# A change to a kernel

A Trainium2 kernel in raw Bass. Each change is traced through the code before it is run; then its result is given, and at the end why.

## The inputs

From the reference program:

~~~python
kernel_name = 'mk_prb_d1_jaxref_r4_b799e8'
~~~

The reference program's inputs, by name, type and shape:

~~~text
L0_attn_x: float32 [16, 1024, 256]
L0_attn_Wq: float32 [256, 256]
L0_attn_bq: float32 [256]
L0_attn_Wk: float32 [256, 256]
L0_attn_bk: float32 [256]
L0_attn_Wv: float32 [256, 256]
L0_attn_bv: float32 [256]
L0_attn_Wo: float32 [256, 256]
L0_attn_bo: float32 [256]
L0_attn_token_positions: int32 [512]
L0_ffn_W_fc: float32 [1024, 256]
L0_ffn_W_proj: float32 [256, 1024]
~~~

## The kernel

This version passes the check below. Parts that the changes do not touch are left out, as marked.

~~~python
from contextlib import ExitStack
import numpy as np
import concourse.bass as bass
from concourse import mybir
F32, F32R, BF16, I32 = mybir.dt.float32, mybir.dt.float32r, mybir.dt.bfloat16, mybir.dt.int32
ALU, ACT, AX = mybir.AluOpType, mybir.ActivationFunctionType, mybir.AxisListType
P = 128
B, S, D = 16, 1024, 256
H, DK, F = 16, 16, 1024
NF = DK // 2
THETA, LN_EPS, SCALE = 10000.0, 1e-5, 1.0 / DK ** 0.5
BETA, THRESHOLD, STEPS = 0.9, 1.0, 5
NT = S // P
G = 512
NG = S // G
KD = D // P
NFT = F // P
NTILE = H // 2
NQUAD = H // 4
VW = DK + 1
BOUND_HALF = 131 / 256
GAP_LIMIT = 64.0 / SCALE
MASKED = -1e30
UNITS = [(0, 0), (3, 0), (2, 0), (1, 0), (0, 1), (7, 1), (6, 1), (5, 1), (4, 1), (1, 1), (2, 1), (3, 1)]
assert sorted(UNITS) == [(kt, g) for kt in range(NT) for g in range(NG) if (g + 1) * G > kt * P]
NU = len(UNITS)
NUNIT = NQUAD * NU
GROUP_END = [n for n in range(NU) if n + 1 == NU or UNITS[n + 1][1] != UNITS[n][1]]
DIAG = [kt // (G // P) == g for kt, g in UNITS]
ND = sum(DIAG)
LAG = 2
NPB = 3
NSLOT = 2
def first_query(kt, g):
    return max(kt * P, g * G)
def width(n):
    kt, g = UNITS[n % NU]
    return (g + 1) * G - first_query(kt, g)
def diag_before(n):
    return n // NU * ND + sum(DIAG[:n % NU])
NFC = NG * NFT
FRONT = 4
MLP_END = NUNIT - 4
def mlp_halves():
    items = [item for i in range(FRONT, NFC) for item in ((0, i), (1, i - 1))] + [(1, NFC - 1)]
    halves = [(c, i, half) for c, i in items for half in range(2)]
    share = [width(n) + G // 2 if n < MLP_END else 0 for n in range(NUNIT + LAG)]
    total, done, steps, taken = sum(share), 0, [], 0
    for n in range(NUNIT + LAG):
        done += share[n]
        upto = len(halves) * done // total
        steps.append(halves[taken:upto])
        taken = upto
    return steps
def spike_thresholds():
    f = np.float32
    def count(y):
        mem, spikes = f(0), 0
        for _ in range(STEPS):
            reset = f(mem - f(THRESHOLD) > 0)
            mem = f(f(f(BETA) * mem + y) - reset * f(THRESHOLD))
            spikes += bool(mem - f(THRESHOLD) > 0)
        return spikes
# ... lines 64 to 72 left out
def layer_kernel(nc, x, wqk, bqk, wv, bv, wfc, wproj, wo, bo, tables, consts, selectors, out):
    edges = spike_thresholds()
    with ExitStack() as ctx:
        KB = 1024
        def here():
            return (nc.sbuf_base + 31) // 32 * 32
        arena_at = here()
        ctx.enter_context(nc.sbuf_tensor("arena", [P, 32 * KB // 4], F32))
        def shared(name, shape, dt, at):
            return nc.alloc_sbuf_tensor_at(name, shape, dt, offset=arena_at + at)
        def sb(name, shape, dt=F32):
            return ctx.enter_context(nc.sbuf_tensor(name, shape, dt))
# ... lines 85 to 137 left out
        recip_dram = nc.dram_tensor("recip_dram", [KD, H // KD, S], F32, kind="Internal").ap()
        pair = [ctx.enter_context(nc.psum_tensor(f"pair{i}", [P, 2, G], F32)) for i in range(4)]
# ... lines 140 to 142 left out
        QK_PAIR = (1, 3, 0, 1)
        v_bank = (pair[3][:, 0, :], pair[2][:, 1, :], pair[2][:, 0, :], pair[3][:, 1, :])
        def sem(name):
            return ctx.enter_context(nc.semaphore(name))
# ... lines 147 to 158 left out
        v_ps, v_copied, v_done = sem("v_ps"), sem("v_copied"), sem("v_done")
        wo_ps, out_done = sem("wo_ps"), sem("out_done")
        out_sent = [sem("out_sent0"), sem("out_sent1")]
        own_done = [sem("own_done0"), sem("own_done1")]
# ... lines 163 to 175 left out
        NMAX = H * NT
        STACK_DMAS = 3 * 2
        HALVES = mlp_halves()
        STEPS_ALL = range(NUNIT + LAG)
        CONTRACTED = {i: n for n in STEPS_ALL for c, i, half in HALVES[n] if c and half}
        XT_AT = {NUNIT - 1: 0, NUNIT: 1}
        Y_AT = {CONTRACTED[g * NFT + NFT - 1]: g for g in range(NG)}
        SPIKES_AT = {CONTRACTED[g * NFT + NFT - 1] + 2 * a + part: (g, a, range(3 * part, 3 * part + 3))
                     for g in range(NG) for a in range(2) for part in range(2)}
        assert max(SPIKES_AT) < NUNIT + LAG
        GROUP_ENDS = {q * NU + n + LAG: (q, g) for q in range(NQUAD) for g, n in enumerate(GROUP_END)}
        STATS_AT, ROOT_AT, XN_AT, BO_AT = 4, 21, 24, 6
        INVERT_AT, DIVIDE_AT = 2 * NU + LAG + 3, 2 * NU + LAG + 9
        stood = sem("stood")
        def alone(eng, s, value):
            eng.wait_ge(s, value)
            eng.sem_inc(stood, 1)
        block = ctx.enter_context(nc.Block())
        @block.sync
        def _(sp):
# ... lines 196 to 206 left out
            def load_x(b, last):
                alone(sp, norm_ps, last + 1)
                sp.dma_start(xn[:, :, :], x[b].rearrange("(t p) d -> p t d", p=P)).then_inc(x_in, 16)
            def load_resid(b):
                sp.dma_start(resid[:, :, :], x[b].rearrange("(t p) d -> p t d", p=P)).then_inc(resid_in, 16)
# ... lines 212 to 224 left out
            def store(b, banks):
                for n in banks:
                    alone(sp, out_done, b * 4 + n + 1)
                    sp.dma_start(out[b].rearrange("(t p) d -> p t d", p=P)[:, 2 * n:2 * n + 2, :],
                                 out_sb[n % 2][:, :, :]).then_inc(out_sent[n % 2], 16)
            def stored(b):
                for s in out_sent:
                    alone(sp, s, (b + 1) * 2 * 16)
            def load_shift(b):
                for n in range(2):
                    if n == 0:
                        sp.wait_ge(norm_used, b + 1)
                    else:
                        alone(sp, shift_in, (b * 2 + 1) * NG * 16)
                        sp.wait_ge(shift_done, b + 1)
                    for g in range(NG):
                        sp.dma_start(q_stack[6:P:64, :, g * G:(g + 1) * G].bitcast(F32),
                                     shift[g * H:(g + 1) * H, :].bitcast(F32)).then_inc(shift_in, 16)
# ... lines 243 to 276 left out
        def _(pool):
            def chained(ins):
                ins.then_inc(ln_step, 1)
# ... lines 280 to 283 left out
            LN_OPS = 5
# ... lines 285 to 298 left out
            def add_bo(b, t):
                if t == 0:
                    pool.wait_ge(resid_in, b * 16 + 16)
                pool.tensor_tensor(resid[:, t, :], resid[:, t, :], bo_sb[:, :], ALU.add).then_inc(xb_done, 1)
            def add_bv(b, tiles):
                for t in tiles:
                    if t % 2 == 0:
                        pool.wait_ge(v_copied, b * 4 + t // 2 + 1)
                    heads = v_sb[:, t, :, 0:DK]
                    pool.tensor_tensor(heads, heads, bv_sb[:, :].rearrange("p (h d) -> p h d", d=DK), ALU.add
                                       ).then_inc(v_done, 1)
            def rotary(b, last):
                for u in range(4):
                    pool.wait_ge(rot_done, b * 4 + u + 1)
                    pool.tensor_tensor(rot[u % 2][:, :, :], rot[u % 2][:, :, :], rot_b[u % 2][:, :, :], ALU.add
                                       ).then_inc(rot_sum, 1)
                    if u == 1:
                        if last is not None:
                            pool.wait_ge(numer_in[1], (last + 1) * 2 * 4 * 16)
                            pool.wait_ge(denom_in, (last + 1) * NQUAD * 16)
                        pool.wait_ge(plane_hi, b * 4 + 2)
                        q, k = (planes[i][:, 0, :, :].bitcast(F32) for i in range(2))
                        pool.tensor_tensor(own_qk[:, 0, :, :], q, k, ALU.mult).then_inc(own_done[0], 1)
            def widest_gap(b):
                alone(pool, gap_done, b + 1)
                pool.partition_all_reduce(gap_all[:, :], gap[:, :], NG * H, bass.bass_isa.ReduceOp.max
                                          ).then_inc(gap_max, 1)
            def h_low(b, i):
                if i >= 2:
                    pool.wait_ge(proj_done, b * NFC + i - 1)
                pool.wait_ge(h_hi_done, b * NFC + i + 1)
                pool.tensor_tensor(h_lo[i % 2][:, :], h_sq[:, :], h_hi[i % 2][:, :].bitcast(F32),
                                   ALU.subtract).then_inc(h_lo_done, 1)
            def mask(b, n):
                alone(pool, exp_done, (b * NUNIT + n) * 2 + 2)
                view = probs[n % NPB][:, :, 0:P]
                pool.affine_select(view, view, [[0, 4], [1, P]], ALU.is_ge, 0.0, base=0,
                                   channel_multiplier=-1).then_inc(mask_done, 1)
            def projection(b, last):
                rotary(b, last)
                add_bv(b, range(4))
                h_low(b, 0)
                h_low(b, 1)
                widest_gap(b)
                for i in range(2, FRONT):
                    h_low(b, i)
            def attention(b, more):
                for n in STEPS_ALL:
                    if n < NUNIT and DIAG[n % NU]:
                        mask(b, n)
                    for c, i, half in HALVES[n]:
                        if not c and half:
                            h_low(b, i)
                    if n < NT // 2:
                        add_bv(b, [NT // 2 + n])
                    if BO_AT <= n < BO_AT + NT:
                        add_bo(b, n - BO_AT)
                    if n == ROOT_AT and more:
                        root(b + 1)
            root(0)
            pool.wait_ge(bias_in, 16 * 2)
            projection(0, None)
            with pool.Fori(0, B - 1) as b:
                attention(b, True)
                projection(b + 1, b)
            attention(B - 1, False)
        @block.scalar
        def _(act):
            def high_xT(b, n):
                g, k = n // 2, n % 2
                act.wait_ge(xT_ps, b * 4 + n + 1)
                act.activation(xT_hi[:, k, g * G:(g + 1) * G], xT_bank[n], ACT.Copy).then_inc(xT_hi_done, 1)
            def high_qk(b, u):
                act.wait_ge(rot_sum, b * 4 + u + 1)
                if u >= 2:
                    act.wait_ge(stacked[u % 2], (b * 2 + 1) * STACK_DMAS * 16)
                    act.wait_ge(own_done[0], b + 1)
                act.activation(planes[u % 2][:, 0, :, :], rot[u % 2][:, :, :], ACT.Copy).then_inc(plane_hi, 1)
                act.activation(squares[:, u, :, :], rot[u % 2][:, :, :], ACT.Square).then_inc(sq_done, 1)
            def take_v(b, n):
                act.wait_ge(v_ps, b * 4 + n + 1)
                act.activation(v_sb[:, 2 * n:2 * n + 2, :, 0:DK], v_bank[n].rearrange(
                    "p (t h d) -> p t h d", t=2, d=DK), ACT.Copy).then_inc(v_copied, 1)
            def rectify(b, i):
                if i >= 1:
                    act.wait_ge(h_lo_done, b * NFC + i)
                act.wait_ge(fc_ps, b * NFC + i + 1)
                act.activation(h_sq[:, :], fc_bank, ACT.Relu).then_inc(relu_done, 1)
            def projection(b):
                high_xT(b, 2)
                high_xT(b, 3)
                high_qk(b, 0)
                high_qk(b, 1)
                for n in range(4):
                    take_v(b, n)
                high_qk(b, 2)
                rectify(b, 0)
                high_qk(b, 3)
                for i in range(1, FRONT):
                    rectify(b, i)
            def attention(b, more):
                for n in STEPS_ALL:
                    if n < NUNIT:
                        w = width(n)
                        if n >= NPB:
                            act.wait_ge(pv_done, b * NUNIT + n - NPB + 1)
                        for pr in range(2):
                            m = 2 * n + pr
                            act.wait_ge(scores_ps, b * 2 * NUNIT + m + 1)
                            act.activation(probs[n % NPB][:, 2 * pr:2 * pr + 2, 0:w], pair[m % NSLOT][:, :, 0:w],
                                           ACT.Exp, scale=SCALE).then_inc(exp_done, 1)
                    for c, i, half in HALVES[n]:
                        if not c and half:
                            rectify(b, i)
                    if more and n in XT_AT:
                        high_xT(b + 1, XT_AT[n])
            for n, (hi, whole) in enumerate(((wqk_hi, wqk_in), (wv_hi, wv_in), (wfc_hi, wfc_in), (wproj_hi, wproj_in))):
                act.wait_ge(w_in[n], 16)
                act.activation(hi[:, :, :], whole[:, :, :], ACT.Copy).then_inc(w_hi, 1)
                if n == 1:
                    for k in range(2):
                        high_xT(0, k)
            projection(0)
            with act.Fori(0, B - 1) as b:
                attention(b, True)
                projection(b + 1)
            attention(B - 1, False)
        @block.vector
        def _(dve):
            dve.memset(k_stack[:, :, :].bitcast(F32), 1.0).then_inc(cleared, 1)
            weights = ((wqk_hi, wqk_lo, wqk_in), (wv_hi, wv_lo, wv_in), (wfc_hi, wfc_lo, wfc_in),
                       (wproj_hi, wproj_lo, wproj_in))
            def low_weight(n):
                hi, lo, whole = weights[n]
                dve.wait_ge(w_hi, n + 1)
                dve.tensor_tensor(lo[:, :, :], whole[:, :, :], hi[:, :, :].bitcast(F32), ALU.subtract).then_inc(w_lo, 1)
            def small_constants():
                dve.wait_ge(consts_in, 16 * 3)
                dve.tensor_copy(sel[:, :], sel_in[:, :]
                                ).then_inc(consts_done, 1)
                dve.tensor_scalar(neg_bqk[:, :], bqk_sb[:, :], -1.0, None, ALU.mult).then_inc(consts_done, 1)
            def statistics(b, t):
                if t == 0:
                    dve.wait_ge(x_in, b * 16 + 16)
                dve.bn_stats(stats[:, t, :], xn[:, t, :]).then_inc(stats_done, 1)
            def variance(b):
                base = b * 6
                dve.wait_ge(stats_done, b * NT + NT)
                dve.tensor_tensor(mean_gap[:, :], stats[:, :, 1], stats[:, :, 4], ALU.subtract).then_inc(vec_step, 1)
                dve.tensor_tensor(mean[:, :], stats[:, :, 1], stats[:, :, 4], ALU.add).then_inc(vec_step, 1)
                dve.tensor_tensor(var[:, :], stats[:, :, 2], stats[:, :, 5], ALU.add).then_inc(vec_step, 1)
                dve.wait_ge(vec_step, base + 3)
                dve.tensor_tensor(mean_gap[:, :], mean_gap[:, :], mean_gap[:, :], ALU.mult).then_inc(vec_step, 1)
                dve.tensor_scalar(mean[:, :], mean[:, :], 0.5, None, ALU.mult).then_inc(vec_step, 1)
                dve.tensor_scalar(var[:, :], var[:, :], 1.0 / D, LN_EPS, ALU.mult, ALU.add).then_inc(vec_step, 1)
                dve.wait_ge(vec_step, base + 6)
                dve.scalar_tensor_tensor(var[:, :], mean_gap[:, :], 0.25, var[:, :], ALU.mult, ALU.add
                                         ).then_inc(var_done, 1)
            def normalise(b, t):
                dve.wait_ge(rstd_done, b + 1)
                dve.tensor_scalar(xn[:, t, :], xn[:, t, :], mean[:, t:t + 1], rstd[:, t:t + 1],
                                  ALU.subtract, ALU.mult).then_inc(xn_done, 1)
            def low_xT(b, n):
                g, k = n // 2, n % 2
                cols = slice(g * G, (g + 1) * G)
                dve.wait_ge(xT_hi_done, b * 4 + n + 1)
                dve.tensor_tensor(xT_lo[:, k, cols], xT_bank[n], xT_hi[:, k, cols].bitcast(F32),
                                  ALU.subtract).then_inc(xT_lo_done, 1)
            def rotate(b, u):
                g, is_k = u // 2, u % 2
                cos, sin = (table[:, n, g * G:(g + 1) * G] for n in range(2))
                even, odd = (pair[QK_PAIR[u]][:, eo, :] for eo in range(2))
                e_bias, o_bias = (bqk_sb[:, 2 * is_k + eo:2 * is_k + eo + 1] for eo in range(2))
                neg_o_bias = neg_bqk[:, 2 * is_k + 1:2 * is_k + 2]
                dve.wait_ge(qk_ps, b * 4 + u + 1)
                if u >= 2:
                    dve.wait_ge(rot_sum, b * 4 + u - 1)
                    dve.wait_ge(sq_done, b * 4 + u - 1)
                    dve.wait_ge(plane_lo, b * 4 + u - 1)
                part = rot[u % 2]
                dve.scalar_tensor_tensor(part[:, 0, :], even, e_bias, cos, ALU.add, ALU.mult)
                dve.scalar_tensor_tensor(part[:, 1, :], even, e_bias, sin, ALU.add, ALU.mult)
                dve.scalar_tensor_tensor(rot_b[u % 2][:, 0, :], odd, neg_o_bias, sin, ALU.subtract, ALU.mult, reverse0=True)
                dve.scalar_tensor_tensor(rot_b[u % 2][:, 1, :], odd, o_bias, cos, ALU.add, ALU.mult).then_inc(rot_done, 1)
            def own_product(b):
                dve.wait_ge(plane_hi, b * 4 + 4)
                q, k = (planes[i][:, 0, :, :].bitcast(F32) for i in range(2))
                dve.tensor_tensor(own_qk[:, 1, :, :], q, k, ALU.mult).then_inc(own_done[1], 1)
            def low_qk(b, u):
                dve.wait_ge(plane_hi, b * 4 + u + 1)
                dve.tensor_tensor(planes[u % 2][:, 1, :, :], rot[u % 2][:, :, :],
                                  planes[u % 2][:, 0, :, :].bitcast(F32), ALU.subtract).then_inc(plane_lo, 1)
            def invert(b, k):
                dve.wait_ge(denom_in, (b * NQUAD + 2 * k + 2) * 16)
                dve.reciprocal(denom[:, :], denom[:, :]).then_inc(recip_done, 1)
            def divide(b, k):
                dve.wait_ge(numer_in[k], (b + 1) * 2 * 4 * 16)
                dve.wait_ge(recip_in, (b * KD + k + 1) * 16)
                dve.tensor_tensor(attn[:, k, :], attn[:, k, :], recip_rows[:, :], ALU.mult).then_inc(attn_done, 1)
            def finish(b, banks):
                for n in banks:
                    if n >= 2:
                        dve.wait_ge(out_sent[n % 2], (b * 2 + 1) * 16)
                    dve.wait_ge(wo_ps, b * 4 + n + 1)
                    dve.tensor_tensor(out_sb[n % 2][:, :, :], pair[n // 2][:, n % 2, :].rearrange(
                        "p (t d) -> p t d", d=D), resid[:, 2 * n:2 * n + 2, :], ALU.add).then_inc(out_done, 1)
            def bound(b):
                dve.wait_ge(norm_ps, b + 1)
                dve.tensor_reduce(bound_max[:, :], norm_bank, AX.X, ALU.max).then_inc(bound_step, 1)
                dve.wait_ge(bound_step, b * 5 + 1)
                for part, to in ((1, q_gap), (2, k_max), (3, k_max1)):
                    dve.tensor_copy(to[:, :], bound_max[32 * part:32 * part + 32, :]).then_inc(bound_step, 1)
                dve.wait_ge(bound_step, b * 5 + 4)
                dve.tensor_tensor(k_max[:, :], k_max[:, :], k_max1[:, :], ALU.max).then_inc(bound_step, 1)
                dve.wait_ge(bound_step, b * 5 + 5)
                dve.scalar_tensor_tensor(gap[:, :], k_max[:, :], BOUND_HALF, q_gap[:, :], ALU.mult, ALU.add
                                         ).then_inc(gap_done, 1)
                dve.tensor_scalar(shift[:, :], norm_bank[0:32, :], k_max[:, 0:1], -BOUND_HALF, ALU.add, ALU.mult
                                  ).then_inc(norm_used, 1)
            def raise_flag(b):
                dve.wait_ge(gap_max, b + 1)
                dve.tensor_scalar(flag[:, :], gap_all[0:1, :], GAP_LIMIT, None, ALU.is_gt).then_inc(flag_done, 1)
            def exact_shift(b):
                flat = pair[0][:, :, :].rearrange("p a q -> p (a q)")
                dve.memset(row_max[:, :, :], 0.0).then_inc(max_step, 1)
                for m in range(NMAX):
                    h, qt = m // NT, m % NT
                    col = qt // (NT // NG) * H + (h % 2) * NTILE + h // 2
                    dve.wait_ge(max_ps, b * (NMAX + 1) + m + 1)
                    dve.tensor_tensor(flat[:, qt * P:(qt + 1) * P], flat[:, qt * P:(qt + 1) * P], causal, ALU.add
                                      ).then_inc(max_step, 1)
                    dve.wait_ge(max_step, b * (NMAX + 1) + m + 2)
                    dve.tensor_reduce(row_max[:, qt, col:col + 1], flat[:, 0:(qt + 1) * P], AX.X, ALU.max
                                      ).then_inc(max_done, 1)
                dve.wait_ge(max_ps, b * (NMAX + 1) + NMAX + 1)
                dve.tensor_tensor(shift[:, :], shift[:, :].bitcast(F32), pair[0][0:NG * H, 0, :], ALU.subtract
                                  ).then_inc(shift_done, 1)
            def settle_shift(b):
                alone(dve, flag_done, b + 1)
                loose = dve.value_load(flag[0:1, 0:1], min_val=0, max_val=1)
                with dve.If(loose > 0):
                    exact_shift(b)
                with dve.Else():
                    dve.sem_inc(max_done, NMAX)
                    dve.sem_inc(max_step, NMAX + 1)
                    dve.sem_inc(shift_done, 1)
            def activate_h(b, i):
                dve.wait_ge(relu_done, b * NFC + i + 1)
                dve.tensor_tensor(h_sq[:, :], h_sq[:, :], h_sq[:, :], ALU.mult).then_inc(sq_h, 1)
                if i >= 2:
                    dve.wait_ge(proj_done, b * NFC + i - 1)
                dve.wait_ge(sq_h, b * NFC + i + 1)
                dve.tensor_copy(h_hi[i % 2][:, :], h_sq[:, :]).then_inc(h_hi_done, 1)
            def spikes(b, g, a, stages):
                base = ((b * NG + g) * 2 + a) * STEPS
                y = y_sb[:, a, :]
                for s in stages:
                    if s == 0:
                        dve.wait_ge(y_copied, b * 4 + g * 2 + a + 1)
                        if g or a:
                            dve.wait_ge(resid_done, b * 4 + g * 2 + a)
                        dve.tensor_scalar(count[:, :], y, edges[s], None, ALU.is_gt).then_inc(spike_step, 1)
                    elif s < STEPS:
                        dve.wait_ge(spike_step, base + s)
                        dve.scalar_tensor_tensor(count[:, :], y, edges[s], count[:, :], ALU.is_gt, ALU.add
                                                 ).then_inc(spike_step, 1)
                    else:
                        dve.wait_ge(xb_done, b * NT + NT)
                        dve.wait_ge(spike_step, base + STEPS)
                        tiles = slice(4 * g + 2 * a, 4 * g + 2 * a + 2)
                        dve.scalar_tensor_tensor(
                            resid[:, tiles, :], count[:, :].rearrange("p (t d) -> p t d", d=D), 1.0 / STEPS,
                            resid[:, tiles, :], ALU.mult, ALU.add).then_inc(resid_done, 1)
            def take_y(b, g):
                dve.wait_ge(proj_done, b * NFC + (g + 1) * NFT)
                if g == 0:
                    dve.wait_ge(xb_done, b * NT + NT)
                else:
                    dve.wait_ge(attn_done, b * KD + 1)
                for a in range(2):
                    dve.tensor_copy(y_sb[:, a, :], proj_bank[:, a, :]).then_inc(y_copied, 1)
            def take_numer(b, quad, g):
                dve.wait_ge(pv_done, b * NUNIT + quad * NU + GROUP_END[g] + 1)
                if g == 0 and quad >= 1:
                    dve.wait_ge(numer_in[(quad - 1) // 2], (b * 2 + (quad - 1) % 2 + 1) * 4 * 16)
                    dve.wait_ge(denom_in, (b * NQUAD + quad) * 16)
                dve.tensor_copy(numer[:, g * G:(g + 1) * G], pv_bank).then_inc(numer_done, 1)
            def projection(b, last):
                low_xT(b, 2)
                rotate(b, 0)
                low_xT(b, 3)
                if last is not None:
                    invert(last, 1)
                rotate(b, 1)
                low_qk(b, 0)
                rotate(b, 2)
                low_qk(b, 1)
                if last is not None:
                    divide(last, 1)
                else:
                    low_weight(2)
                rotate(b, 3)
                low_qk(b, 2)
                if last is None:
                    low_weight(3)
                activate_h(b, 0)
                own_product(b)
                low_qk(b, 3)
                if last is not None:
                    finish(last, range(2))
                activate_h(b, 1)
                bound(b)
                raise_flag(b)
                settle_shift(b)
                if last is not None:
                    finish(last, range(2, 4))
                for i in range(2, FRONT):
                    activate_h(b, i)
            def attention(b, more):
                for n in STEPS_ALL:
                    if n in GROUP_ENDS:
                        take_numer(b, *GROUP_ENDS[n])
                    if n in Y_AT:
                        take_y(b, Y_AT[n])
                    if n in SPIKES_AT:
                        spikes(b, *SPIKES_AT[n])
                    if n == INVERT_AT:
                        invert(b, 0)
                    if n == DIVIDE_AT:
                        divide(b, 0)
                    if more:
                        if STATS_AT <= n < STATS_AT + NT:
                            statistics(b + 1, n - STATS_AT)
                        if n == STATS_AT + NT:
                            variance(b + 1)
                        if XN_AT <= n < XN_AT + NT:
                            normalise(b + 1, n - XN_AT)
                        if n in XT_AT:
                            low_xT(b + 1, XT_AT[n])
                    for c, i, half in HALVES[n]:
                        if not c and half:
                            activate_h(b, i)
            for t in range(NT):
                statistics(0, t)
            variance(0)
            small_constants()
            low_weight(0)
            low_weight(1)
            for t in range(NT):
                normalise(0, t)
            for n in range(2):
                low_xT(0, n)
            dve.wait_ge(table_in, 16)
            dve.wait_ge(consts_done, 2)
            projection(0, None)
            with dve.Fori(0, B - 1) as b:
                attention(b, True)
                projection(b + 1, b)
            attention(B - 1, False)
            invert(B - 1, 1)
            divide(B - 1, 1)
            finish(B - 1, range(4))
        @block.tensor
        def _(pe):
            def split_product(bank, parts):
                for n, (lhsT, rhs) in enumerate(parts):
                    ins = pe.matmul(bank, lhsT, rhs, start=n == 0, stop=n == len(parts) - 1)
                return ins
            def transpose(b, n, last):
                g, k = n // 2, n % 2
                pe.wait_ge(xn_done, b * NT + 4 * g + 4)
                if n == 3:
                    pe.wait_ge(xT_lo_done, b * 4 + 1)
                if n == 0 and last is not None:
                    pe.wait_ge(relu_done, last * NFC + NFC)
                if n == 1 and last is not None:
                    pe.wait_ge(exp_done, (last + 1) * NUNIT * 2 - 1)
                for t in range(4):
                    ins = pe.transpose(xT_bank[n][:, t * P:(t + 1) * P], xn[:, 4 * g + t, k * P:(k + 1) * P], ident)
                ins.then_inc(xT_ps, 1)
            def queries_keys(b, last):
                for u in range(4):
                    g, is_k = u // 2, u % 2
                    cols = slice(g * G, (g + 1) * G)
                    pe.wait_ge(xT_lo_done, b * 4 + (2 if u < 2 else 4))
                    if u == 0 and last is not None:
                        pe.wait_ge(exp_done, (last + 1) * NUNIT * 2)
                    if u == 0:
                        transpose(b, 2, last)
                    if u == 1:
                        transpose(b, 3, last)
                        if last is not None:
                            pe.wait_ge(y_copied, last * 4 + 4)
                    if u == 3:
                        pe.wait_ge(rot_done, b * 4 + 1)
                    for eo in range(2):
                        m = slice((2 * is_k + eo) * P, (2 * is_k + eo + 1) * P)
                        parts = [p for k in range(KD) for p in (
                            (wqk_hi[:, k, m], xT_hi[:, k, cols]), (wqk_lo[:, k, m], xT_hi[:, k, cols]),
                            (wqk_hi[:, k, m], xT_lo[:, k, cols]))]
                        ins = split_product(pair[QK_PAIR[u]][:, eo, :], parts)
                    ins.then_inc(qk_ps, 1)
            def values(b, last):
                for t in range(NT):
                    n = t // 2
                    cols = slice(t * P, (t + 1) * P)
                    if t == 0:
                        pe.wait_ge(rot_done, b * 4 + 2)
                    if t == 4 and last is not None:
                        pe.wait_ge(numer_done, (last + 1) * NQUAD * 2)
                    parts = [p for k in range(KD) for p in (
                        (xT_hi[:, k, cols], wv_hi[:, k, :]), (xT_hi[:, k, cols], wv_lo[:, k, :]),
                        (xT_lo[:, k, cols], wv_hi[:, k, :]))]
                    ins = split_product(v_bank[n][:, (t % 2) * D:(t % 2 + 1) * D], parts)
                    if t % 2:
                        ins.then_inc(v_ps, 1)
            def output(b, next_b, tiles):
                pe.wait_ge(attn_done, b * KD + KD)
                for t in tiles:
                    n = t // 2
                    if next_b is not None and t == 0:
                        pe.wait_ge(rot_done, next_b * 4 + 3)
                    if next_b is not None and t == 4:
                        pe.wait_ge(rot_done, next_b * 4 + 4)
                    ins = split_product(pair[n // 2][:, n % 2, (t % 2) * D:(t % 2 + 1) * D],
                                        [(attn[:, k, t * P:(t + 1) * P], wo_sb[:, k, :]) for k in range(KD)])
                    if t % 2:
                        ins.then_inc(wo_ps, 1)
            def norms(b):
                pe.wait_ge(v_copied, b * 4 + 3)
                pe.wait_ge(sq_done, b * 4 + 4)
                for s in own_done:
                    pe.wait_ge(s, b + 1)
                both = [(g, eo) for g in range(NG) for eo in range(2)]
                split_product(norm_bank[0:32, :], [(by_one[g], squares[:, 2 * g, eo, :]) for g, eo in both])
                split_product(norm_bank[32:64, :], [(by_half[g], squares[:, 2 * g, eo, :]) for g, eo in both]
                              + [(by_minus[g], own_qk[:, g, eo, :]) for g, eo in both])
                split_product(norm_bank[64:96, :], [(by_one_twice, squares[:, 1, eo, :]) for eo in range(2)])
                ins = split_product(norm_bank[96:128, :], [(by_one[1], squares[:, 3, eo, :]) for eo in range(2)])
                ins.then_inc(norm_ps, 1)
            def row_maxima(b, last):
                flat = pair[0][:, :, :].rearrange("p a q -> p (a q)")
                for m in range(NMAX):
                    h, qt = m // NT, m % NT
                    rows = slice(64 * (h % 2), 64 * (h % 2) + 64)
                    if m == 0:
                        pe.wait_ge(shift_in, b * 2 * NG * 16 + NG * 16)
                        if last is not None:
                            pe.wait_ge(out_done, last * 4 + 2)
                        for s in stacked:
                            pe.wait_ge(s, (b + 1) * 2 * STACK_DMAS * 16)
                    else:
                        pe.wait_ge(max_done, b * NMAX + m)
                    for g in range(qt * P // G + 1):
                        w = min(G, (qt + 1) * P - g * G)
                        ins = pe.matmul(flat[:, g * G:g * G + w], q_stack[rows, h // 2, qt * P:(qt + 1) * P],
                                        k_stack[rows, h // 2, g * G:g * G + w], start=True, stop=True)
                    ins.then_inc(max_ps, 1)
                pe.wait_ge(max_done, (b + 1) * NMAX)
                for t in range(NT // NG):
                    for g in range(NG):
                        ins = pe.matmul(pair[0][0:NG * H, 0, t * P:(t + 1) * P], row_max[:, g * (NT // NG) + t, :], ident,
                                        start=g == 0, stop=g == NG - 1)
                ins.then_inc(max_ps, 1)
            def expand(b, i, half):
                g, f = i // NFT, i % NFT
                cols, m = slice(g * G, (g + 1) * G), slice(f * P, (f + 1) * P)
                if half == 0:
                    if i == 0:
                        pe.wait_ge(v_copied, b * 4 + 2)
                    else:
                        pe.wait_ge(relu_done, b * NFC + i)
                k = half
                for n, (w, xT) in enumerate(((wfc_hi, xT_hi), (wfc_lo, xT_hi), (wfc_hi, xT_lo))):
                    ins = pe.matmul(fc_bank, w[:, k, m], xT[:, k, cols], start=half == 0 and n == 0,
                                    stop=half == 1 and n == 2)
                if half:
                    ins.then_inc(fc_ps, 1)
            def contract(b, i, half):
                g, f = i // NFT, i % NFT
                if half == 0:
                    if i == 0:
                        pe.wait_ge(v_copied, b * 4 + 4)
                    pe.wait_ge(h_lo_done, b * NFC + i + 1)
                if f == 0 and g:
                    pe.wait_ge(y_copied, b * 4 + half + 1)
                for a in range(2):
                    t = 2 * half + a
                    cols = slice(t * P, (t + 1) * P)
                    for n, (h, w) in enumerate(((h_hi, wproj_hi), (h_hi, wproj_lo), (h_lo, wproj_hi))):
                        ins = pe.matmul(proj_bank[:, half, a * D:(a + 1) * D], h[i % 2][:, cols], w[:, f, :],
                                        start=f == 0 and n == 0 and a == 0, stop=f == NFT - 1 and n == 2,
                                        skip_group_check=True)
                if half:
                    ins.then_inc(proj_done, 1)
            def whole(step, b, i):
                for half in range(2):
                    step(b, i, half)
            def projection(b, last):
                if last is None:
                    pe.wait_ge(w_lo, 1)
                queries_keys(b, last)
                if last is None:
                    pe.wait_ge(w_lo, 2)
                values(b, last)
                if last is None:
                    pe.wait_ge(w_lo, 3)
                    pe.wait_ge(consts_done, 2)
                whole(expand, b, 0)
                if last is not None:
                    output(last, b, range(4))
                whole(expand, b, 1)
                if last is not None:
                    output(last, b, range(4, 6))
                norms(b)
                if last is None:
                    pe.wait_ge(w_lo, 4)
                whole(contract, b, 0)
                whole(expand, b, 2)
                if last is not None:
                    output(last, b, range(6, NT))
                whole(contract, b, 1)
                alone(pe, flag_done, b + 1)
                loose = pe.value_load(flag[0:1, 0:1], min_val=0, max_val=1)
                with pe.If(loose > 0):
                    row_maxima(b, last)
                with pe.Else():
                    pe.sem_inc(max_ps, NMAX + 1)
                for i in range(3, FRONT):
                    whole(expand, b, i)
                    whole(contract, b, i - 1)
            def scores(b, n, last):
                quad, (kt, g) = n // NU, UNITS[n % NU]
                q0 = first_query(kt, g)
                for pr in range(2):
                    m = 2 * n + pr
                    if m >= NSLOT:
                        pe.wait_ge(exp_done, b * 2 * NUNIT + m - NSLOT + 1)
                    elif last is not None:
                        pe.wait_ge(out_done, last * 4 + 2 * m + 2)
                    for half in range(2):
                        rows = slice(64 * half, 64 * half + 64)
                        tile = 2 * quad + pr
                        ins = pe.matmul(pair[m % NSLOT][:, half, 0:width(n)],
                                        k_stack[rows, tile, kt * P:(kt + 1) * P], q_stack[rows, tile, q0:(g + 1) * G],
                                        start=True, stop=True)
                    ins.then_inc(scores_ps, 1)
            def weigh(b, n):
                quad, (kt, g) = n // NU, UNITS[n % NU]
                q0 = first_query(kt, g)
                first, end = kt == 0, n % NU in GROUP_END
                pe.wait_ge(exp_done, b * 2 * NUNIT + 2 * n + 2)
                if DIAG[n % NU]:
                    pe.wait_ge(mask_done, b * NQUAD * ND + diag_before(n) + 1)
                if n == 0:
                    pe.wait_ge(v_done, b * NT + NT // 2)
                    pe.wait_ge(norm_used, b + 1)
                elif first:
                    pe.wait_ge(numer_done, b * NQUAD * 2 + quad * 2 + g)
                    if n == GROUP_END[0] + 1:
                        pe.wait_ge(v_done, b * NT + NT)
                for i in range(4):
                    ins = pe.matmul(pv_bank[32 * i:32 * i + VW, q0 - g * G:G], v_sb[:, kt, 4 * quad + i, :],
                                    probs[n % NPB][:, i, 0:width(n)], start=first, stop=end, skip_group_check=True)
                ins.then_inc(pv_done, 1)
            def attention(b, last, more):
                for s in stacked:
                    pe.wait_ge(s, (b + 1) * 2 * STACK_DMAS * 16)
                pe.wait_ge(shift_in, (b + 1) * 2 * NG * 16)
                for n in STEPS_ALL:
                    if n < NUNIT:
                        scores(b, n, last)
                    for c, i, half in HALVES[n]:
                        (contract if c else expand)(b, i, half)
                    if more and n in XT_AT:
                        transpose(b + 1, XT_AT[n], b)
                    if n >= LAG:
                        weigh(b, n - LAG)
            pe.wait_ge(consts_in, 16 * 3)
            for n in range(2):
                transpose(0, n, None)
            projection(0, None)
            pe.wait_ge(wo_in, 16)
            with pe.Fori(0, B - 1) as b:
                attention(b, None, True)
                projection(b + 1, b)
            attention(B - 1, None, False)
            output(B - 1, None, range(NT))
def rotary_tables():
    inv_freq = (np.float32(1.0) / np.float32(THETA) ** (np.arange(0, DK, 2, dtype=np.float32) / np.float32(DK))).astype(np.float32)
    angles = np.arange(S, dtype=np.float32)[None, :] * inv_freq[:, None]
    rows = np.tile(np.repeat(np.arange(NF), NTILE), 2)
    return np.stack([np.cos(angles), np.sin(angles)]).astype(np.float32)[:, rows, :]
def fixed_masks():
    i = np.arange(P)
    ident = (i[:, None] == i[None, :]).astype(np.float32)
    causal = np.where(i[None, :] <= i[:, None], 0.0, MASKED).astype(np.float32)
    head = i // 64 * NTILE + i % NTILE
    mine = (head[:, None] == np.arange(H)[None, :]).astype(np.float32)
    zero = np.zeros_like(mine)
    sel = [zero, mine, zero, np.float32(BOUND_HALF) * mine, zero, -mine, zero, mine, mine]
    return np.concatenate([ident, causal], axis=1), np.concatenate(sel, axis=1)
def kernel(**inputs):
    import concourse.bacc as _bacc
    from concourse.bass_utils import run_bass_kernel_spmd as _run
    a = {n.split("_", 1)[1]: np.ascontiguousarray(inputs[n]) for n in inputs}
    half, freq, tile = (v.ravel() for v in np.meshgrid(np.arange(2), np.arange(NF), np.arange(NTILE), indexing="ij"))
    column = (2 * tile + half) * DK + 2 * freq
    order = [column, column + 1]
    laid = {
        "x": a["attn_x"],
        "wqk": np.concatenate([a[w][o].T for w in ("attn_Wq", "attn_Wk") for o in order], axis=1),
        "bqk": np.stack([a[v][o] for v in ("attn_bq", "attn_bk") for o in order], axis=1),
        "wv": a["attn_Wv"].T,
        "bv": a["attn_bv"],
        "wfc": a["ffn_W_fc"].T,
        "wproj": a["ffn_W_proj"].T,
        "wo": a["attn_Wo"].T,
        "bo": a["attn_bo"],
        "tables": rotary_tables(),
        "consts": fixed_masks()[0],
        "selectors": fixed_masks()[1],
    }
    nc = _bacc.Bacc("TRN2", target_bir_lowering=False, num_devices=1, dynamic_dma_scratch_size=1024)
    arrays, args = {}, []
    for name, v in laid.items():
        v = np.ascontiguousarray(v)
        arrays[f"in_{name}"] = v
        args.append(nc.dram_tensor(f"in_{name}", v.shape, mybir.dt.from_np(v.dtype), kind="ExternalInput").ap())
    args.append(nc.dram_tensor("out", (B, S, D), F32, kind="ExternalOutput").ap())
    layer_kernel(nc, *args)
    r = _run(nc, [arrays], core_ids=[0])
    return r.results[0]["out"]
~~~

## The check

Each version is built for the chip and then run in the instruction-level simulator with its race detector on. The run must end, and the outputs must be finite and agree with the reference within bounds. A version can fail by a data race, a semaphore race, a deadlock, NaN or inf, wrong values, a read of memory that it has not written, or a refusal by the build. The simulator fills memory that was never written with NaN and refuses most reads of bytes that still belong to an earlier tile.

## Change 1, to the kernel above

~~~diff
--- before.py
+++ after.py
@@ -610,9 +610,10 @@
                 bound(b)
                 raise_flag(b)
                 settle_shift(b)
+                activate_h(b, 2)
                 if last is not None:
                     finish(last, range(2, 4))
-                for i in range(2, FRONT):
+                for i in range(3, FRONT):
                     activate_h(b, i)
             def attention(b, more):
                 for n in STEPS_ALL:
@@ -827,15 +828,15 @@
                 for i in range(3, FRONT):
                     whole(expand, b, i)
                     whole(contract, b, i - 1)
-            def scores(b, n, last):
+                if last is not None:
+                    pe.wait_ge(out_done, last * 4 + 4)
+            def scores(b, n):
                 quad, (kt, g) = n // NU, UNITS[n % NU]
                 q0 = first_query(kt, g)
                 for pr in range(2):
                     m = 2 * n + pr
                     if m >= NSLOT:
                         pe.wait_ge(exp_done, b * 2 * NUNIT + m - NSLOT + 1)
-                    elif last is not None:
-                        pe.wait_ge(out_done, last * 4 + 2 * m + 2)
                     for half in range(2):
                         rows = slice(64 * half, 64 * half + 64)
                         tile = 2 * quad + pr
@@ -861,13 +862,13 @@
                     ins = pe.matmul(pv_bank[32 * i:32 * i + VW, q0 - g * G:G], v_sb[:, kt, 4 * quad + i, :],
                                     probs[n % NPB][:, i, 0:width(n)], start=first, stop=end, skip_group_check=True)
                 ins.then_inc(pv_done, 1)
-            def attention(b, last, more):
+            def attention(b, more):
                 for s in stacked:
                     pe.wait_ge(s, (b + 1) * 2 * STACK_DMAS * 16)
                 pe.wait_ge(shift_in, (b + 1) * 2 * NG * 16)
                 for n in STEPS_ALL:
                     if n < NUNIT:
-                        scores(b, n, last)
+                        scores(b, n)
                     for c, i, half in HALVES[n]:
                         (contract if c else expand)(b, i, half)
                     if more and n in XT_AT:
@@ -880,9 +881,9 @@
             projection(0, None)
             pe.wait_ge(wo_in, 16)
             with pe.Fori(0, B - 1) as b:
-                attention(b, None, True)
+                attention(b, True)
                 projection(b + 1, b)
-            attention(B - 1, None, False)
+            attention(B - 1, False)
             output(B - 1, None, range(NT))
 def rotary_tables():
     inv_freq = (np.float32(1.0) / np.float32(THETA) ** (np.arange(0, DK, 2, dtype=np.float32) / np.float32(DK))).astype(np.float32)
~~~

### Trace

1. The diff, hunk by hunk.
 - DVE `projection`: `activate_h(b, 2)` moves ahead of `finish(last, range(2, 4))`, and the tail loop keeps only i = 3. Touched: `h_sq`, `h_hi[0]`, `pair[1]`, `resid`, `out_sb`, `relu_done`, `sq_h`, `h_hi_done`, `out_done`.
 - PE `projection`: ends with `pe.wait_ge(out_done, last * 4 + 4)` when `last` is given.
 - PE `scores`: loses the parameter `last` and the `elif` wait on `out_done`.
 - PE `attention` and its two calls: the `last` argument is dropped.

2. Was the removed `elif` ever live? The old calls were `attention(b, None, True)` and `attention(B - 1, None, False)`, so `last` was None in every `scores` call and that wait was never emitted. Its removal takes no instruction away. The call sites match the new signatures: `scores(b, n)`, `attention(b, True)`, `attention(B - 1, False)`. No use of `last` remains in either body, since `transpose(b + 1, XT_AT[n], b)` passes `b`.

3. What then kept `scores` off banks that `finish` still reads? `finish(last, n)` reads `pair[n // 2][:, n % 2, :]`, so n = 2, 3 read both banks of `pair[1]`. `scores(b, 0)` with pr = 1 writes `pair[1]`, as m % NSLOT = 1. Before the change, DVE ran `finish(last, 2..3)` and then `activate_h(b, 2)`. Pool's `h_low(b, 2)` waits for `h_hi_done` b*16+3, and PE's `contract(b, 2)` waits for `h_lo_done` b*16+3 before `scores`. That chain covered the read. Moving `activate_h(b, 2)` ahead breaks it: `h_hi_done` b*16+3 no longer implies that `finish` ran.

4. Does the new wait replace it? In the loop, `projection(b + 1, b)` gives `last` = b, so PE waits for `out_done` b*4+4. `finish` increments `out_done` once per bank, four per batch, at n = 0, 1 and then 2, 3. After batch 0's four, the count is 4, and PE waits for 0*4+4 = 4. A middle trip, last = 7, gives 32; the final one, last = 14, gives 60. The increment sits on the `tensor_tensor` that reads `pair[1]`. The Trainium skill's PSUM page says engine-attached updates fire on completion, so the read of bank n = 3 is over when the wait passes. Only then do the next `attention` matmuls issue on the same PE queue.

5. Could value 4 be met without n = 2 or n = 3? All four increments come from DVE, which the skill's PSUM page gives as a strict FIFO queue, and no other printed line increments `out_done`. Next-batch increments need PE's later `output`, behind this wait. The value has one meaning.

6. Does PE write `pair[1]` between the end of `output(last, b, range(6, NT))` and the wait? What follows is `contract(b, 1)` on `proj_bank`, the flag branch whose `row_maxima` uses `pair[0]`, and then `expand(b, 3)` and `contract(b, 2)`. The bank definitions of `fc_bank` and `proj_bank` are left out, yet their guards are `v_copied` counts, tying them to `v_bank` in `pair[2]` and `pair[3]`; the diff moves neither definition. `row_maxima` keeps its own `out_done` last*4+2 wait for `pair[0]`.

7. Can `activate_h(b, 2)` now block ahead of `finish`? It needs `relu_done` b*16+3. ACT's `rectify(b, 2)` waits for `h_lo_done` b*16+2 and `fc_ps` b*16+3. The first comes from Pool's `h_low(b, 1)`, which needs `h_hi_done` b*16+2 from `activate_h(b, 1)`, earlier on DVE. The second comes from `whole(expand, b, 2)`, which PE issues before `output(last, b, range(6, NT))`. PE reaches it after `norms(b)` and `contract(b, 0)`. `contract(b, 0)` needs only `h_lo_done` b*16+1 and v copies. None of these waits for `out_done` b*4+3 or more.

8. The second wait in `activate_h(b, 2)` is `proj_done` b*16+1, posted by `contract(b, 0)`, again ahead. That also protects `h_hi[0]`: its last reader, `contract(b, 0)`, has completed before the `tensor_copy` writes it. `h_low(b, 2)` keeps the matching wait for `h_lo[0]`. For `h_sq`, Relu 2 starts only after `h_lo_done` b*16+2, so Pool's read for i = 1 is over.

9. Does the branch alter this? If `loose` is set, PE and DVE exchange `max_ps` and `max_done` inside `row_maxima` and `exact_shift`, and `activate_h(b, 2)` comes after `settle_shift` on DVE exactly as in the old order. PE's later `expand(b, 3)` waits for `relu_done` b*16+3, which needs ACT only. ACT's `rectify(b, 3)` then needs `h_lo_done` b*16+3, now available earlier.

10. Can PE's new wait close a cycle? `finish(last, 2)` waits for `out_sent[0]` (last*2+1)*16 and `wo_ps` last*4+3. The latter's matmuls precede the wait on PE. The former comes from SP's store of bank 0, gated by `out_done` last*4+1, given before `bound(b)`. SP's calling order is left out. The old PE already needed this `finish` before `contract(b, 2)`, so PE's need on SP moves later, not earlier.

11. Other readers of the old implied order: `resid` is read by `finish(last, 2..3)` and rewritten by `load_resid` and then by Pool's `add_bo`. Pool waits for `resid_in` before the first tile, though the call of `load_resid` is left out. Pool's `h_low(b, 3)` still needs `activate_h(b, 3)`, which stays after `finish`, so Pool enters `attention` after the read as well. ACT's first Exp of the batch waits for `scores_ps`, which follows PE's new wait.

12. First and last batches. `projection(0, None)` emits no `out_done` wait and no `finish`; its DVE order of activations 0, 1, 2, 3 is unchanged. The `pair[0]` and `pair[1]` reads by `rotate` precede `activate_h(0, 2)`, whose chain reaches PE through `contract(0, 2)`. After `attention(B - 1, False)`, `output` and `finish(B - 1, range(4))` are untouched.

13. Forecast: the riskiest new access is the `scores` write of `pair[1]` against `finish(last, 2..3)`, and `pe.wait_ge(out_done, last * 4 + 4)` closes it. No cycle or stale buffer was found, and the unseen SP order is the remaining uncertainty. The version should pass.

Verdict before the run: it passes the check (chance of passing: 95 in 100).

### Result

The version passed the check.

## Why change 1 passed

A near version failed with a data race:

~~~text
PsumBankConflict: PSUM bank conflict (core 0): PE WRITE(pair1) and the earlier DVE READ(pair1) both use PSUM bank 2, partitions 0-31, and nothing orders them: the earlier instruction is DVE instruction #200 and engine PE is only synchronized with DVE instructions through #199.
Prior Instruction I-3939 : DVE TensorTensor wait:S[wo_ps]>=R[DVE_tmp_2965] out=[dt.float32@out_sb0_64_set:[[512, 128], [1, 512]]] in=[dt.float32@pair1_set:[[1024, 128], [1, 512]], dt.float32@resid_set+1024:[[2048, 128], [1, 512]]] op=AluOpType.add  update:S[out_done]++1
[cut]
~~~

From that version to this one:

~~~diff
--- before.py
+++ after.py
@@ -829,5 +829,7 @@
                     whole(expand, b, i)
                     whole(contract, b, i - 1)
-            def scores(b, n, last):
+                if last is not None:
+                    pe.wait_ge(out_done, last * 4 + 4)
+            def scores(b, n):
                 quad, (kt, g) = n // NU, UNITS[n % NU]
                 q0 = first_query(kt, g)
@@ -836,6 +838,4 @@
                     if m >= NSLOT:
                         pe.wait_ge(exp_done, b * 2 * NUNIT + m - NSLOT + 1)
-                    elif last is not None:
-                        pe.wait_ge(out_done, last * 4 + 2 * m + 2)
                     for half in range(2):
                         rows = slice(64 * half, 64 * half + 64)
@@ -863,5 +863,5 @@
                                     probs[n % NPB][:, i, 0:width(n)], start=first, stop=end, skip_group_check=True)
                 ins.then_inc(pv_done, 1)
-            def attention(b, last, more):
+            def attention(b, more):
                 for s in stacked:
                     pe.wait_ge(s, (b + 1) * 2 * STACK_DMAS * 16)
@@ -869,5 +869,5 @@
                 for n in STEPS_ALL:
                     if n < NUNIT:
-                        scores(b, n, last)
+                        scores(b, n)
                     for c, i, half in HALVES[n]:
                         (contract if c else expand)(b, i, half)
@@ -882,7 +882,7 @@
             pe.wait_ge(wo_in, 16)
             with pe.Fori(0, B - 1) as b:
-                attention(b, None, True)
+                attention(b, True)
                 projection(b + 1, b)
-            attention(B - 1, None, False)
+            attention(B - 1, False)
             output(B - 1, None, range(NT))
 def rotary_tables():
~~~

The weak place is `pair[1]` at the batch boundary. `finish(last, range(2, 4))` reads both of its banks on DVE, and `scores(b, 0)` with pr = 1 writes them on PE. Before the change, `activate_h(b, 2)` stood after that `finish`, so PE reached it through `h_hi_done`, Pool's `h_low(b, 2)`, `h_lo_done` and `contract(b, 2)`. Moving `activate_h(b, 2)` ahead cuts this chain. The old `elif last is not None` wait could not help: both calls passed None for `last`, so it was never emitted.

`pe.wait_ge(out_done, last * 4 + 4)` at the end of PE's `projection` restores the order. The fourth `out_done` increment of a batch sits on the `tensor_tensor` that reads bank n = 3, and DVE is a strict FIFO.

The near version lacks that line. Its message names a PE write of `pair1` against a DVE `TensorTensor` that reads `pair1` and `resid`, writes `out_sb0` and updates `out_done`. An `out_sb0` target from `pair1` is n = 2 of `finish`. PE was synchronised only through DVE #199, the instruction before it (#200); that #199 is the copy in `activate_h(b, 2)` is likely. The rule comes from the message, and the PSUM page gives it too: two engines on one bank and quadrant must be ordered.

The trace in hindsight. Steps 3 and 4 decided it: the broken chain through `h_hi_done`, and the `out_done` wait that replaces it. Step 2 correctly found the removed `elif` dead. The counts 4, 32 and 60 for last = 0, 7 and 14 recount correctly. One clause of step 9 is false: `relu_done` b*16+3 does not need "ACT only", because `rectify(b, 2)` also waits for Pool's `h_lo_done` b*16+2 and PE's `fc_ps` b*16+3, as step 7 says; both are posted without the moved `finish`, so the conclusion stands. In step 7 the bound meant is `out_done` last*4+3, since b there is the batch of `projection`; none of the waits listed needs that count either. Step 10 rested partly on SP's left-out calling order, and step 6 on left-out bank definitions; the pass settles both for the simulator only. Not run on a chip.

To carry over. When work that signals another engine is moved ahead of a PSUM read on its own engine, check whether that signal was what ordered the read before the next write of the bank, and whether any explicit wait meant to cover it is really emitted with the arguments passed.
